# A change to a kernel

A Trainium2 kernel in Tile for eight cores. Each change is traced through the code before it is run; then its result is given, and at the end why.

## The inputs

From the reference program:

~~~python
kernel_name = 'mk_conv_preact_d4_conv_nchw2048_r4_1588b6'
~~~

The reference program's inputs, by name, type and shape, before any split over the cores:

~~~text
x: bfloat16 [4, 512, 16, 32]
L0_conv_gate_w: bfloat16 [8, 512]
L0_conv_w1: bfloat16 [8, 1024, 512]
L0_conv_w2: bfloat16 [8, 512, 1024]
L0_conv_w3: bfloat16 [8, 1024, 512]
L1_conv_w3: bfloat16 [512, 1, 3]
L1_conv_w7: bfloat16 [512, 1, 7]
L1_conv_w15: bfloat16 [512, 1, 15]
L1_conv_w_mix: bfloat16 [32, 96]
L2_conv_w3: bfloat16 [512, 1, 3]
L2_conv_w7: bfloat16 [512, 1, 7]
L2_conv_w15: bfloat16 [512, 1, 15]
L2_conv_w_mix: bfloat16 [32, 96]
L3_conv_w3: bfloat16 [512, 1, 3]
L3_conv_w7: bfloat16 [512, 1, 7]
L3_conv_w15: bfloat16 [512, 1, 15]
L3_conv_w_mix: bfloat16 [32, 96]
~~~

## The kernel

This version passes the check below.

~~~python
import contextlib
import numpy as np
import concourse.bass as bass
from concourse import mybir
BF = mybir.dt.bfloat16
F32 = mybir.dt.float32
I32 = mybir.dt.int32
U32 = mybir.dt.uint32
ALU = mybir.AluOpType
ACT = mybir.ActivationFunctionType
AX = mybir.AxisListType
GROUPS = [list(range(8))]
NT = 2048
D = 512
F = 1024
W = 96
TL = 32
HP = TL + 8 * W
TAPS = (3, 7, 15)
JB = (2, 3, 5)
JU = (6, 10, 18)
J4 = (8, 12, 20)
NN = 76
NH = 12
NTOK = 304
def input_shard_spec():
    return {}
def _consts():
    p = np.arange(128)
    cb = np.zeros((128, 512), np.float32)
    cb[:, 0:128] = np.eye(128)
    cb[:, 128:256] = (p[:, None] > p[None, :])
    cb[:, 256:384] = 1.0
    cb[:, 384:512] = p[None, :]
    cf = np.zeros((128, 136), np.float32)
    cf[:, 0:128] = (p[:, None] // 16 == p[None, :] // 16) / 16.0
    cf[:, 128:136] = np.arange(8)[None]
    return cb, cf
def kernel(tc, ins, outs, dbg=None):
    nc = tc.nc
    V, S, PE, GP, SY = nc.vector, nc.scalar, nc.tensor, nc.gpsimd, nc.sync
    xin = ins["x"][:, :, :, :].rearrange("b t h d -> (b t) (h d)")
    cbn, cfn = _consts()
    import ml_dtypes
    btab = nc.inline_tensor(cbn.astype(ml_dtypes.bfloat16), name="btab")
    ftab = nc.inline_tensor(cfn, name="ftab")
    hm = np.ones((8, 128, NN), np.float32)
    hm[0::2, :, 0:NH] = 0.0
    htab = nc.inline_tensor(hm.reshape(8, 128 * NN), name="htab")
    with contextlib.ExitStack() as es:
        cp = es.enter_context(tc.sbuf_pool(name="cp", bufs=1))
        wk = es.enter_context(tc.sbuf_pool(name="wk", bufs=2))
        ps = es.enter_context(tc.psum_pool(name="ps", bufs=2))
        pid_s = SY.partition_id()
        x_own = cp.tile([128, 3, D], BF, name="x_own")
        SY.dma_start(x_own[:, 1:3, :], xin[bass.ds(pid_s * 256, 256), :].rearrange("(b p) d -> p b d", p=128))
        cb = cp.tile([128, 512], BF, name="cb")
        S.dma_start(cb[:], btab[:, :])
        cf = cp.tile([128, 136], F32, name="cf")
        S.dma_start(cf[:], ftab[:, :])
        gate = cp.tile([8, D], BF, name="gate")
        SY.dma_start(gate[:], ins["L0_conv_gate_w"][:, :])
        ident, tri, ones, iot = (cb[:, 128 * i:128 * i + 128] for i in range(4))
        gsum = cf[:, 0:128]
        iota8 = cf[:, 128:136]
        mhalf = cp.tile([128, 4], F32, name="mhalf")
        GP.memset(mhalf[:], -0.5)
        onesn = cp.tile([128, 128], BF, name="onesn")
        GP.memset(onesn[:], 1.0 / 8192.0)
        epst = cp.tile([128, 1], F32, name="epst")
        GP.memset(epst[:], 1e-5)
        actw = wk.tile([128, 1], F32, name="actw")
        S.activation(out=actw[:], in_=mhalf[:, 0:1], func=ACT.Silu)
        w1r = cp.tile([128, 8, D], BF, name="w1r", tag="rawA")
        w32r = cp.tile([128, 2, 4096], BF, name="w32r", tag="rawBC")
        w3r = w32r[:, 0].rearrange("p (b d) -> p b d", b=8)
        w2r = w32r[:, 1].rearrange("p (b f) -> p b f", b=4)
        SY.dma_start(w1r[:], ins["L0_conv_w1"][bass.ds(pid_s, 1), :, :].rearrange("o (b p) d -> p (o b) d", p=128))
        SY.dma_start(x_own[:, 0, :], xin[bass.ds((pid_s * 256 + (NT - 128)) % NT, 128), :])
        SY.dma_start(w3r, ins["L0_conv_w3"][bass.ds(pid_s, 1), :, :].rearrange("o (b p) d -> p (o b) d", p=128))
        SY.dma_start(w2r, ins["L0_conv_w2"][bass.ds(pid_s, 1), :, :].rearrange("o (b p) f -> p (o b) f", p=128))
        wmix = cp.tile([32, 3, 96], BF, name="wmix")
        traw = cp.tile([128, 3, 100], BF, name="traw")
        ROFF = (0, 12, 40)
        SOFF = (0, 24, 64)
        for l in range(3):
            SY.dma_start(wmix[:, l, :], ins[f"L{l+1}_conv_w_mix"][:, :])
            for s, k in enumerate(TAPS):
                SY.dma_start(traw[:, l, ROFF[s]:ROFF[s] + 4 * k].rearrange("p (h k) -> p h k", k=k), ins[f"L{l+1}_conv_w{k}"][:, :, :].rearrange("(h p) o k -> p h (o k)", p=128))
        hmask = cp.tile([128, NN], F32, name="hmask")
        SY.dma_start(hmask[:], htab[bass.ds(pid_s, 1), :].rearrange("o (p f) -> (o p) f", p=128))
        gT = cp.tile([128, 4, 8], BF, name="gT")
        sg = cp.tile([128, 8], F32, name="sg")
        mrn = cp.tile([128, 3, 3], F32, name="mrn")
        Mk = cp.tile([128, 3, 8], BF, name="Mk")
        Wg = cp.tile([128, 3, 8], F32, name="Wg")
        def gating(bs, first):
            n = len(bs)
            sl_ = slice(bs[0], bs[0] + n)
            if first:
                gtp = ps.tile([128, 4, 8], BF, name="gtp", tag="sm")
                for c in range(4):
                    PE.transpose(gtp[:, c, :], gate[:, 128 * c:128 * c + 128], ident[0:8, 0:8])
            xtp = ps.tile([128, 8, 128], BF, name="xtp", tag="Y")
            for i, b in enumerate(bs):
                for c in range(4):
                    PE.transpose(xtp[:, i * 4 + c, :], x_own[:, b, 128 * c:128 * c + 128], ident)
            xT = wk.tile([128, 8, 128], BF, name="xT", bufs=1)
            S.copy(out=xT[:, 0:4 * n, :], in_=xtp[:, 0:4 * n, :])
            if first:
                S.copy(out=gT[:], in_=gtp[:])
            st6 = wk.tile([128, n, 6], F32, name=f"st6{n}", bufs=1)
            mv = wk.tile([128, n, 2], F32, name=f"mv{n}", bufs=1)
            for i, b in enumerate(bs):
                V.bn_stats(out=st6[:, i, :], in_=x_own[:, b, :])
                V.bn_aggr(out=mv[:, i, :], in_=st6[:, i, :])
            me = wk.tile([128, n, 2], F32, name=f"me{n}", bufs=1)
            V.tensor_copy(out=me[:, :, 0], in_=mv[:, :, 0])
            V.tensor_tensor(out=me[:, :, 1], in0=mv[:, :, 0], in1=mv[:, :, 0], op=ALU.mult)
            V.tensor_tensor(out=me[:, :, 1], in0=me[:, :, 1], in1=mv[:, :, 1], op=ALU.add)
            gps = ps.tile([128, 2 * n], F32, name="gps", tag="sm")
            PE.matmul(gps[:], lhsT=gsum, rhs=me[:].rearrange("p b k -> p (b k)"), start=True, stop=True)
            gm = wk.tile([128, n, 2], F32, name=f"gm{n}", bufs=1)
            V.tensor_copy(out=gm[:].rearrange("p b k -> p (b k)"), in_=gps[:])
            lg = ps.tile([128, 3, 8], F32, name="lg", tag="sm")
            for i in range(n):
                for c in range(4):
                    PE.matmul(lg[:, i, :], lhsT=xT[:, i * 4 + c, :], rhs=gT[:, c, :], start=(c == 0), stop=(c == 3))
            if first:
                for c in range(4):
                    PE.matmul(lg[:, 2, :], lhsT=ones, rhs=gT[:, c, :], start=(c == 0), stop=(c == 3))
                V.tensor_copy(out=sg[:], in_=lg[:, 2, :])
            V.tensor_scalar(out=mrn[:, sl_, 0], in0=gm[:, :, 0], scalar1=-1.0, scalar2=None, op0=ALU.mult)
            m8 = wk.tile([128, n, 8], F32, name=f"m8{n}", bufs=1)
            ix = wk.tile([128, n, 8], U32, name=f"ix{n}", bufs=1)
            lc = wk.tile([128, n, 8], F32, name=f"lc{n}", bufs=1)
            for i, b in enumerate(bs):
                V.scalar_tensor_tensor(out=lc[:, i, :], in0=sg[:], scalar=mrn[:, b, 0:1], in1=lg[:, i, :], op0=ALU.mult, op1=ALU.add)
            for i, b in enumerate(bs):
                V.max(out=m8[:, i, :], in_=lc[:, i, :])
            for i, b in enumerate(bs):
                V.max_index(out=ix[:, i, :], in_max=m8[:, i, :], in_values=lc[:, i, :])
            ixf = wk.tile([128, n, 2], F32, name=f"ixf{n}", bufs=1)
            V.tensor_copy(out=ixf[:], in_=ix[:, :, 0:2])
            tk = wk.tile([128, n, 2, 8], F32, name=f"tk{n}", bufs=1)
            V.tensor_tensor(out=tk[:], in0=iota8.unsqueeze(1).unsqueeze(1).broadcast_to([128, n, 2, 8]), in1=ixf[:].unsqueeze(3).broadcast_to([128, n, 2, 8]), op=ALU.is_equal)
            V.tensor_tensor(out=Mk[:, sl_, :], in0=tk[:, :, 0, :], in1=tk[:, :, 1, :], op=ALU.add)
            def rest():
                var = wk.tile([128, n], F32, name=f"var{n}", bufs=1)
                V.tensor_tensor(out=var[:], in0=gm[:, :, 0], in1=gm[:, :, 0], op=ALU.mult)
                V.scalar_tensor_tensor(out=var[:], in0=gm[:, :, 1], scalar=1e-5, in1=var[:], op0=ALU.add, op1=ALU.subtract)
                GP.tensor_tensor(out=mrn[:, sl_, 1], in0=var[:], in1=mhalf[:, 0:n], op=ALU.pow)
                V.tensor_tensor(out=mrn[:, sl_, 2], in0=mrn[:, sl_, 0], in1=mrn[:, sl_, 1], op=ALU.mult)
            def weights():
                dd = wk.tile([128, n], F32, name=f"dd{n}", bufs=1)
                V.tensor_tensor(out=dd[:], in0=m8[:, :, 0], in1=m8[:, :, 1], op=ALU.subtract)
                V.tensor_tensor(out=dd[:], in0=dd[:], in1=mrn[:, sl_, 1], op=ALU.mult)
                th = wk.tile([128, n], F32, name=f"th{n}", bufs=1)
                S.activation(out=th[:], in_=dd[:], func=ACT.Tanh, scale=0.5)
                gw = wk.tile([128, n, 2], F32, name=f"gw{n}", bufs=1)
                for k in range(2):
                    V.tensor_scalar(out=gw[:, :, k], in0=th[:], scalar1=0.5 - k, scalar2=0.5, op0=ALU.mult, op1=ALU.add)
                V.tensor_tensor(out=tk[:], in0=tk[:], in1=gw[:].unsqueeze(3).broadcast_to([128, n, 2, 8]), op=ALU.mult)
                V.tensor_tensor(out=Wg[:, sl_, :], in0=tk[:, :, 0, :], in1=tk[:, :, 1, :], op=ALU.add)
            return rest, weights
        rest0, weights0 = gating([1, 2], True)
        SC = ps.tile([128, 3, 8], F32, name="SC", tag="sm")
        PE.matmul(SC[:, 1:3, :], lhsT=tri, rhs=Mk[:, 1:3, :], start=True, stop=False, skip_group_check=True)
        PE.matmul(SC[:, 1, :], lhsT=ones, rhs=Mk[:, 2, :], start=False, stop=True, skip_group_check=True)
        sla = wk.tile([128, 2, 8], F32, name="sla", bufs=1)
        V.tensor_scalar(out=sla[:], in0=Mk[:, 1:3, :], scalar1=1000.0, scalar2=float(W - 1 - 1000), op0=ALU.mult, op1=ALU.add)
        rest0()
        sl2 = wk.tile([128, 16, 2], BF, name="sl2", bufs=1)
        V.tensor_tensor(out=sl2[:], in0=sla[:].rearrange("p b e -> p (b e)").unsqueeze(2).broadcast_to([128, 16, 2]), in1=SC[:, 1:3, :].rearrange("p b e -> p (b e)").unsqueeze(2).broadcast_to([128, 16, 2]), op=ALU.subtract)
        P = cp.tile([128, 2, 8, W], BF, name="P", tag="P")
        xn0 = cp.tile([128, 2, D], BF, name="xn0")
        for b in range(2):
            V.tensor_tensor(out=P[:, b].rearrange("p e (x y) -> p e x y", y=2),
                            in0=iot[:, 0:W].rearrange("p (x y) -> p x y", y=2).unsqueeze(1).broadcast_to([128, 8, W // 2, 2]),
                            in1=sl2[:, 8 * b:8 * b + 8, :].unsqueeze(2).broadcast_to([128, 8, W // 2, 2]), op=ALU.is_equal)
        for b in range(2):
            V.tensor_scalar(out=xn0[:, b, :], in0=x_own[:, 1 + b, :], scalar1=mrn[:, 1 + b, 1:2], scalar2=mrn[:, 1 + b, 2:3], op0=ALU.mult, op1=ALU.add)
        def evac(eng, out, in_):
            (S.copy if eng == "S" else V.tensor_copy)(out=out, in_=in_)
        xs = [cp.tile([128, 8, 2, W], BF, name=f"xs{z}", tag=f"xs{z}") for z in range(2)]
        xr = [cp.tile([128, 8, 2, W], BF, name=f"xr{z}", tag=f"xr{z}") for z in range(2)]
        with tc.collective(replica_groups=GROUPS, shared_outs=[xr[0][:], xr[1][:]], sems=2) as cc:
            incs = []
            for z in range(2):
                for ci in range(2):
                    c = 2 * z + ci
                    for eh in range(2):
                        dp = ps.tile([128, 4, W], F32, name="dp", tag="Y")
                        for b in range(2):
                            mmd = PE.matmul(dp[:].rearrange("p e w -> p (e w)"), lhsT=xn0[:, b, 128 * c:128 * c + 128], rhs=P[:, b, 4 * eh:4 * eh + 4, :].rearrange("p e w -> p (e w)"), start=(b == 0), stop=(b == 1))
                        evac("SV"[eh], xs[z][:, 4 * eh:4 * eh + 4, ci, :], dp[:])
                incs.append(cc.remote_dma_broadcast_einops(xr[z][:].rearrange("p s c w -> p s (c w)"), xs[z][:].rearrange("p s c w -> p s (c w)"), remote_sem=cc.sems[z], rearrange="R P S F -> S P R F"))
            for z in range(2):
                cc.wait_inc(cc.sems[z], incs[z], acquire=[xr[z][:]])
        w1T = cp.tile([128, 4, F], BF, name="w1T", tag="w1T")
        w3T = cp.tile([128, 4, F], BF, name="w3T", tag="w3T")
        w2T = cp.tile([128, 8, D], BF, name="w2T")
        for wr, wT in ((w1r[:], w1T), (w3r, w3T)):
            for c2 in range(2):
                tp = ps.tile([128, 2, 1024], BF, name="tpw", tag="A")
                for c in range(2):
                    for fb in range(8):
                        PE.transpose(tp[:, c, 128 * fb:128 * fb + 128], wr[:, fb, 128 * (2 * c2 + c):128 * (2 * c2 + c) + 128], ident)
                    evac("SV"[c], wT[:, 2 * c2 + c, :], tp[:, c, :])
        for f2 in range(2):
            tp = ps.tile([128, 2, 1024], BF, name="tpw", tag="A")
            for f in range(4):
                for db in range(4):
                    PE.transpose(tp[:, f // 2, 512 * (f % 2) + 128 * db:512 * (f % 2) + 128 * db + 128], w2r[:, db, 128 * (4 * f2 + f):128 * (4 * f2 + f) + 128], ident)
            for c in range(2):
                evac("SV"[c], w2T[:, 4 * f2 + 2 * c:4 * f2 + 2 * c + 2, :].rearrange("p f d -> p (f d)"), tp[:, c, :])
        RP = cp.tile([128, 4, 3, 136], BF, name="RP", tag="hT")
        GP.memset(RP[:], 0.0)
        for b in range(4):
            for s, K in enumerate(TAPS):
                GP.tensor_copy(out=RP[:, b, :, SOFF[s]:SOFF[s] + 4 * JU[s]].rearrange("p l (h u) -> p l h u", u=JU[s])[:, :, :, b:b + K],
                               in_=traw[:, :, ROFF[s]:ROFF[s] + 4 * K].rearrange("p l (h k) -> p l h k", k=K))
        wsel = cp.tile([128, 4, 408, 2], BF, name="wsel")
        for h2 in range(2):
            tp = ps.tile([128, 2, 512], F32, name="tapp", tag="A")
            for h1 in range(2):
                h4 = 2 * h2 + h1
                for b in range(4):
                    PE.matmul(tp[32 * b:32 * b + 32, h1, 0:408], lhsT=ident[:, 32 * h4:32 * h4 + 32], rhs=RP[:, b].rearrange("p l n -> p (l n)"), start=True, stop=True, skip_group_check=True)
                S.copy(out=wsel[:, h4], in_=tp[:, h1, 0:408].unsqueeze(2).broadcast_to([128, 408, 2]))
        wmT = cp.tile([128, 3, 3, 32], BF, name="wmT")
        mp = ps.tile([128, 9, 32], F32, name="mp", tag="sm")
        for i in range(9):
            for b in range(4):
                PE.matmul(mp[32 * b:32 * b + 32, i, :], lhsT=wmix[:, i // 3, 32 * (i % 3):32 * (i % 3) + 32], rhs=ident[0:32, 0:32], start=(i == 0), stop=(i == 8), skip_group_check=True)
        S.copy(out=wmT[:].rearrange("p l i c -> p (l i) c"), in_=mp[:])
        rest1, weights1 = gating([0], False)
        rest1()
        PE.matmul(SC[:, 0, :], lhsT=tri, rhs=Mk[:, 0, :], start=True, stop=True, skip_group_check=True)
        rel = cp.tile([128, 3, 8], F32, name="rel")
        for b0, b1, k in ((0, 1, TL - 1), (1, 3, TL + W - 1)):
            V.tensor_scalar(out=rel[:, b0:b1, :], in0=SC[:, b0:b1, :], scalar1=-1.0, scalar2=float(k), op0=ALU.mult, op1=ALU.add)
        weights0()
        weights1()
        yr2 = cp.tile([128, 2, 8, 256], BF, name="yr2", tag="rawA")
        yr = [yr2[:, z] for z in range(2)]
        ys = cp.tile([128, 2, 8, 256], BF, name="ys", tag="w1T")
        Sel = cp.tile([128, 8, NTOK], BF, name="Sel", tag="Sel")
        def sel_piece(b, e4):
            tp = ps.tile([128, 4, 128], BF, name="tp", tag="Y")
            for k in range(4):
                e = e4 * 4 + k
                sT = wk.tile([128, 128], BF, name="sT", bufs=4)
                V.tensor_scalar(out=sT[:], in0=iot, scalar1=rel[:, b, e:e + 1], scalar2=Wg[:, b, e:e + 1], op0=ALU.is_equal, op1=ALU.mult)
                PE.transpose(tp[:, k, :], sT[:], ident)
            if b == 0:
                evac("SV"[e4], Sel[:, e4 * 4:e4 * 4 + 4, 0:48], tp[:, :, 80:128])
            else:
                evac("SV"[e4], Sel[:, e4 * 4:e4 * 4 + 4, 128 * b - 80:128 * b + 48], tp[:])
        hT = cp.tile([128, 8, HP], BF, name="hT", tag="hT")
        GP.memset(hT[:, :, 0:TL], 0.0)
        HC = 4 * W
        for f in range(8):
            for hh in range(2):
                pp = ps.tile([128, 2, 512], F32, name="pp", tag="A")
                for i, wT in enumerate((w1T, w3T)):
                    for c in range(4):
                        PE.matmul(pp[:, i, 0:HC].rearrange("p (s w) -> p s w", w=W), lhsT=wT[:, c, 128 * f:128 * f + 128], rhs=xr[c // 2][:, 4 * hh:4 * hh + 4, c % 2, :], start=(c == 0), stop=(c == 3))
                sl = wk.tile([128, HC], BF, name="sl", bufs=3)
                S.activation(out=sl[:], in_=pp[:, 0, 0:HC], func=ACT.Silu)
                V.tensor_tensor(out=hT[:, f, TL + hh * HC:TL + hh * HC + HC], in0=sl[:], in1=pp[:, 1, 0:HC], op=ALU.mult)
            if f >= 2:
                sel_piece((f - 2) // 2, (f - 2) % 2)
        with tc.collective(replica_groups=GROUPS, shared_outs=[yr2[:]], sems=2) as cc:
            incs = []
            for z in range(2):
                for d2 in range(4):
                    yp = ps.tile([128, 2, 256], F32, name="yp", tag="Y")
                    for k in range(2):
                        d = 2 * d2 + k
                        for f in range(8):
                            PE.matmul(yp[:, k, :], lhsT=hT[:, f, W * d:W * d + 128], rhs=w2T[:, f, 256 * z:256 * z + 256], start=(f == 0), stop=(f == 7))
                    evac("SV"[d2 % 2], ys[:, z, 2 * d2:2 * d2 + 2, :], yp[:])
                incs.append(cc.remote_dma_broadcast_einops(yr[z], ys[:, z], remote_sem=cc.sems[z], rearrange="R P S F -> S P R F"))
            for z in range(2):
                cc.wait_inc(cc.sems[z], incs[z], acquire=[yr[z]])
        S.activation(out=actw[:], in_=hT[:, 7, 0:1], func=ACT.Sqrt, scale=0.0)
        cv5 = cp.tile([128, 5, 16, NN], BF, name="cv5", tag="hT")
        xb = cp.tile([128, 16, NN], BF, name="xb0", tag="P")
        sq = cv5[:, 4]
        stp = ps.tile([128, 2, NN], F32, name="stp", tag="sm")
        def stats(stp, xb, h0, h1, n0, first, last):
            S.activation(out=sq[:, h0:h1, n0:], in_=xb[:, h0:h1, n0:], func=ACT.Square)
            for h in range(h0, h1):
                PE.matmul(stp[:, 0, n0:], lhsT=onesn[:], rhs=xb[:, h, n0:], start=(first and h == h0), stop=False, skip_group_check=True)
            for h in range(h0, h1):
                PE.matmul(stp[:, 1, n0:], lhsT=onesn[:], rhs=sq[:, h, n0:], start=False, stop=(last and h == h1 - 1), skip_group_check=True)
        for z in range(2):
            cpt = ps.tile([128, 2, 512], F32, name="cpt", tag="A")
            for ci in range(2):
                cc_ = slice(128 * (2 * z + ci), 128 * (2 * z + ci) + 128)
                PE.matmul(cpt[:, ci, 0:48], lhsT=x_own[:, 0, cc_], rhs=ident[:, 80:128], start=True, stop=False, skip_group_check=True)
                for b in range(2):
                    PE.matmul(cpt[:, ci, 48 + 128 * b:176 + 128 * b], lhsT=x_own[:, 1 + b, cc_], rhs=ident, start=False, stop=False, skip_group_check=True)
            for ci in range(2):
                for e in range(8):
                    PE.matmul(cpt[:, ci, 0:NTOK], lhsT=yr[z][:, e, 128 * ci:128 * ci + 128], rhs=Sel[:, e, :], start=False, stop=(e == 7), skip_group_check=True)
            for a in range(4):
                q = 3 - a
                for hh in range(4):
                    evac("SVV"[(a * 4 + hh) % 3], xb[32 * q:32 * q + 32, 8 * z + hh:8 * z + 8:4, :], cpt[32 * hh:32 * hh + 32, :, a:NTOK:4])
            stats(stp, xb, 8 * z, 8 * z + 8, 0, z == 0, z == 1)
        if dbg is not None:
            SY.dma_start(dbg["x1"][:, :], xb[:].rearrange("p h n -> p (h n)"))
        Ts = {}
        TAGS = {(1, 0): "w3T", (1, 1): "w2T", (2, 0): "xs0", (2, 1): "w1T", (2, 2): "rawBC"}
        def build_T(l, eng, s):
            T = cp.tile([128, 16, J4[s], 32], BF, name=f"T{l}{s}", tag=TAGS.get((l, s), f"T{l}{s}"))
            Ts[l, s] = T
            GP.memset(T[:, :, 0:2, :], 0.0)
            for h in range(16):
                    r = (16 * s + h) % 3
                    eng.tensor_tensor(out=T[:, h, 2:, :].rearrange("p u (x y) -> p u x y", y=2),
                                      in0=wsel[:, h % 4, l * 136 + SOFF[s] + (h // 4) * JU[s]:l * 136 + SOFF[s] + (h // 4 + 1) * JU[s], :].unsqueeze(2).broadcast_to([128, JU[s], 16, 2]),
                                      in1=wmT[:, l, r, :].rearrange("p (x y) -> p x y", y=2).unsqueeze(1).broadcast_to([128, JU[s], 16, 2]), op=ALU.mult)
        for l, eng in ((0, V), (1, V), (2, GP)):
            for s in ((2, 0, 1) if l != 0 else (0, 1, 2)):
                build_T(l, eng, s)
        for l in range(3):
            n0 = 4 * l
            nw = NN - n0
            ng = 19 - l
            red = wk.tile([128, 2, 19], F32, name="red")
            V.tensor_reduce(out=red[:, :, l:], in_=stp[:, :, n0:].rearrange("p k (g f) -> p k g f", f=4), axis=AX.X, op=ALU.add)
            m2 = wk.tile([128, 19], F32, name="m2")
            V.tensor_tensor(out=m2[:, l:], in0=red[:, 0, l:], in1=red[:, 0, l:], op=ALU.mult)
            vv = wk.tile([128, 19], F32, name="vv")
            V.tensor_tensor(out=vv[:, l:], in0=red[:, 1, l:], in1=m2[:, l:], op=ALU.subtract)
            rn = wk.tile([128, 19], F32, name="rn")
            S.activation(out=vv[:, l:], in_=vv[:, l:], func=ACT.Sqrt, bias=epst[:])
            V.reciprocal(out=rn[:, l:], in_=vv[:, l:])
            re = wk.tile([128, 2, 19, 4], BF, name="re")
            V.tensor_tensor(out=re[:, 0, l:, :], in0=hmask[:].rearrange("p (g f) -> p g f", f=4)[:, l:, :], in1=rn[:, l:].unsqueeze(2).broadcast_to([128, ng, 4]), op=ALU.mult)
            V.scalar_tensor_tensor(out=re[:, 1, l:, :], in0=red[:, 0, l:].unsqueeze(2).broadcast_to([128, ng, 4]), scalar=-1.0, in1=re[:, 0, l:, :], op0=ALU.mult, op1=ALU.mult)
            ref = re[:].rearrange("p k g f -> p k (g f)")
            xn = cv5[:, 2 + l % 2]
            for g in range(4):
                hs = slice(4 * g, 4 * g + 4)
                V.tensor_tensor(out=xn[:, hs, n0:], in0=xb[:, hs, n0:], in1=ref[:, 0, n0:].unsqueeze(1).broadcast_to([128, 4, nw]), op=ALU.mult)
                V.tensor_tensor(out=xn[:, hs, n0:], in0=xn[:, hs, n0:], in1=ref[:, 1, n0:].unsqueeze(1).broadcast_to([128, 4, nw]), op=ALU.add)
            n1 = n0 + 4
            if l < 2:
                xb2 = cv5[:, l]
                stp = ps.tile([128, 2, NN], F32, name="stp", tag="sm")
            else:
                xb2 = cp.tile([128, 16, NN], BF, name="xb3", tag="xr0")[:]
            for g in range(4):
                if g % 2 == 0:
                    cv = ps.tile([128, 2, 512], F32, name="cv", tag="A")
                cvg = cv[:, g % 2, 0:4 * NN].rearrange("p (h n) -> p h n", n=NN)
                first = True
                for hh in range(4):
                    h = 4 * g + hh
                    o = cvg[:, hh, n1:]
                    for i3 in range(3):
                        i_ = 3 * h + i3
                        s, hs = i_ // 16, i_ % 16
                        J = JB[s]
                        Th = Ts[l, s][:, hs, :, :].rearrange("p u d -> p (u d)")
                        for j in range(J):
                            jj = J - 1 - j
                            rhs = xn[:, hs, n1 - j:NN - j]
                            PE.matmul(o, lhsT=Th[:, 128 * jj:128 * jj + 128], rhs=rhs, start=first, stop=(hh == 3 and i3 == 2 and jj == 0), skip_group_check=True)
                            first = False
                V.tensor_tensor(out=xb2[:, 4 * g:4 * g + 4, n1:], in0=cvg[:, :, n1:], in1=xb[:, 4 * g:4 * g + 4, n1:], op=ALU.add)
                if l < 2:
                    stats(stp, xb2, 4 * g, 4 * g + 4, n1, g == 0, g == 3)
            xb = xb2
            if dbg is not None:
                GP.memset(xb2[:, :, 0:n1], 0.0)
                SY.dma_start(dbg[f"x{l+2}"][:, :], xb2.rearrange("p h n -> p (h n)"))
        of = outs[0][:, :, :, :].rearrange("b t h d -> (b t) (h d)").rearrange("(s n a) c -> n s a c", s=8, a=4)
        fo2 = cp.tile([64, 2, 4, 8, 32], BF, name="fo2", tag="Sel")
        fin = [cp.tile([64, 8, 4, 256], BF, name=f"fin{z}", tag=("T01", "w3T")[z]) for z in range(2)]
        with tc.collective(replica_groups=GROUPS, shared_outs=[fin[0][:], fin[1][:]], sems=2) as cc:
            for z in range(2):
                tp = ps.tile([64, 8, 128], BF, name="tpo", tag="Y")
                for k in range(8):
                    PE.transpose(tp[:, k, :], xb[:, 8 * z + k, NH:], ident)
                fo = fo2[:, z]
                for a in range(4):
                    evac("SV"[a % 2], fo[:, a], tp[:, :, 32 * (3 - a):32 * (3 - a) + 32])
                inc = cc.remote_dma_broadcast_einops(fin[z][:].rearrange("p s a c -> p s (a c)"), fo.rearrange("p a h d -> p (a h d)"), remote_sem=cc.sems[z], repeat="R p f -> S p R f")
                cc.wait_inc(cc.sems[z], inc, acquire=[fin[z][:]])
                for s8 in range(8):
                    (SY, S)[s8 % 2].dma_start(of[:, s8, :, 256 * z:256 * z + 256], fin[z][:, s8])
~~~

## The check

Each version is built for the chip and then run in the instruction-level simulator with its race detector on. The run must end, and the outputs must be finite and agree with the reference within bounds. A version can fail by a data race, a semaphore race, a deadlock, NaN or inf, wrong values, a read of memory that it has not written, or a refusal by the build. The simulator fills memory that was never written with NaN and refuses most reads of bytes that still belong to an earlier tile. Tile gives a tile its slot at its first write; tiles of one tag take their slots in the order in which the code first writes them, while other ready work may be reordered; a deadlock over slots is found when the kernel is built.

## Change 1, to the kernel above

~~~diff
--- before.py
+++ after.py
@@ -52,6 +52,10 @@
         wk = es.enter_context(tc.sbuf_pool(name="wk", bufs=2))
         ps = es.enter_context(tc.psum_pool(name="ps", bufs=2))
         pid_s = SY.partition_id()
+        ET = mybir.EngineType
+        es.enter_context(tc.manual_schedule(engines={ET.PE, ET.Activation, ET.DVE, ET.Pool, ET.SP}))
+        def evac(eng, out, in_):
+            (S.copy if eng == "S" else V.tensor_copy)(out=out, in_=in_)
         x_own = cp.tile([128, 3, D], BF, name="x_own")
         SY.dma_start(x_own[:, 1:3, :], xin[bass.ds(pid_s * 256, 256), :].rearrange("(b p) d -> p b d", p=128))
         cb = cp.tile([128, 512], BF, name="cb")
@@ -76,9 +80,9 @@
         w3r = w32r[:, 0].rearrange("p (b d) -> p b d", b=8)
         w2r = w32r[:, 1].rearrange("p (b f) -> p b f", b=4)
         SY.dma_start(w1r[:], ins["L0_conv_w1"][bass.ds(pid_s, 1), :, :].rearrange("o (b p) d -> p (o b) d", p=128))
-        SY.dma_start(x_own[:, 0, :], xin[bass.ds((pid_s * 256 + (NT - 128)) % NT, 128), :])
+        XH = lambda: SY.dma_start(x_own[:, 0, :], xin[bass.ds((pid_s * 256 + (NT - 128)) % NT, 128), :])
+        XH()
         SY.dma_start(w3r, ins["L0_conv_w3"][bass.ds(pid_s, 1), :, :].rearrange("o (b p) d -> p (o b) d", p=128))
-        SY.dma_start(w2r, ins["L0_conv_w2"][bass.ds(pid_s, 1), :, :].rearrange("o (b p) f -> p (o b) f", p=128))
         wmix = cp.tile([32, 3, 96], BF, name="wmix")
         traw = cp.tile([128, 3, 100], BF, name="traw")
         ROFF = (0, 12, 40)
@@ -87,6 +91,7 @@
             SY.dma_start(wmix[:, l, :], ins[f"L{l+1}_conv_w_mix"][:, :])
             for s, k in enumerate(TAPS):
                 SY.dma_start(traw[:, l, ROFF[s]:ROFF[s] + 4 * k].rearrange("p (h k) -> p h k", k=k), ins[f"L{l+1}_conv_w{k}"][:, :, :].rearrange("(h p) o k -> p h (o k)", p=128))
+        SY.dma_start(w2r, ins["L0_conv_w2"][bass.ds(pid_s, 1), :, :].rearrange("o (b p) f -> p (o b) f", p=128))
         hmask = cp.tile([128, NN], F32, name="hmask")
         SY.dma_start(hmask[:], htab[bass.ds(pid_s, 1), :].rearrange("o (p f) -> (o p) f", p=128))
         gT = cp.tile([128, 4, 8], BF, name="gT")
@@ -164,6 +169,26 @@
                 V.tensor_tensor(out=Wg[:, sl_, :], in0=tk[:, :, 0, :], in1=tk[:, :, 1, :], op=ALU.add)
             return rest, weights
         rest0, weights0 = gating([1, 2], True)
+        w1T = cp.tile([128, 4, F], BF, name="w1T", tag="w1T")
+        w3T = cp.tile([128, 4, F], BF, name="w3T", tag="w3T")
+        w2T = cp.tile([128, 8, D], BF, name="w2T", tag="w2T")
+        def wtile(wr, c2):
+            tp = ps.tile([128, 2, 1024], BF, name="tpw", tag="A")
+            for c in range(2):
+                for fb in range(8):
+                    PE.transpose(tp[:, c, 128 * fb:128 * fb + 128], wr[:, fb, 128 * (2 * c2 + c):128 * (2 * c2 + c) + 128], ident)
+            return tp
+        def wevac(wT, c2, tp, engs):
+            for c in range(2):
+                evac(engs[c], wT[:, 2 * c2 + c, :], tp[:, c, :])
+        def w2piece(i):
+            tp = ps.tile([128, 1024], BF, name="tpw2", tag="Y")
+            for f in range(2):
+                for db in range(4):
+                    PE.transpose(tp[:, 512 * f + 128 * db:512 * f + 128 * db + 128], w2r[:, db, 128 * (2 * i + f):128 * (2 * i + f) + 128], ident)
+            S.copy(out=w2T[:, 2 * i:2 * i + 2, :].rearrange("p f d -> p (f d)"), in_=tp[:])
+        tpa = wtile(w1r[:], 0)
+        wevac(w1T, 0, tpa, "SS")
         SC = ps.tile([128, 3, 8], F32, name="SC", tag="sm")
         PE.matmul(SC[:, 1:3, :], lhsT=tri, rhs=Mk[:, 1:3, :], start=True, stop=False, skip_group_check=True)
         PE.matmul(SC[:, 1, :], lhsT=ones, rhs=Mk[:, 2, :], start=False, stop=True, skip_group_check=True)
@@ -180,8 +205,7 @@
                             in1=sl2[:, 8 * b:8 * b + 8, :].unsqueeze(2).broadcast_to([128, 8, W // 2, 2]), op=ALU.is_equal)
         for b in range(2):
             V.tensor_scalar(out=xn0[:, b, :], in0=x_own[:, 1 + b, :], scalar1=mrn[:, 1 + b, 1:2], scalar2=mrn[:, 1 + b, 2:3], op0=ALU.mult, op1=ALU.add)
-        def evac(eng, out, in_):
-            (S.copy if eng == "S" else V.tensor_copy)(out=out, in_=in_)
+        tpb = wtile(w1r[:], 1)
         xs = [cp.tile([128, 8, 2, W], BF, name=f"xs{z}", tag=f"xs{z}") for z in range(2)]
         xr = [cp.tile([128, 8, 2, W], BF, name=f"xr{z}", tag=f"xr{z}") for z in range(2)]
         with tc.collective(replica_groups=GROUPS, shared_outs=[xr[0][:], xr[1][:]], sems=2) as cc:
@@ -197,51 +221,36 @@
                 incs.append(cc.remote_dma_broadcast_einops(xr[z][:].rearrange("p s c w -> p s (c w)"), xs[z][:].rearrange("p s c w -> p s (c w)"), remote_sem=cc.sems[z], rearrange="R P S F -> S P R F"))
             for z in range(2):
                 cc.wait_inc(cc.sems[z], incs[z], acquire=[xr[z][:]])
-        w1T = cp.tile([128, 4, F], BF, name="w1T", tag="w1T")
-        w3T = cp.tile([128, 4, F], BF, name="w3T", tag="w3T")
-        w2T = cp.tile([128, 8, D], BF, name="w2T")
-        for wr, wT in ((w1r[:], w1T), (w3r, w3T)):
-            for c2 in range(2):
-                tp = ps.tile([128, 2, 1024], BF, name="tpw", tag="A")
-                for c in range(2):
-                    for fb in range(8):
-                        PE.transpose(tp[:, c, 128 * fb:128 * fb + 128], wr[:, fb, 128 * (2 * c2 + c):128 * (2 * c2 + c) + 128], ident)
-                    evac("SV"[c], wT[:, 2 * c2 + c, :], tp[:, c, :])
-        for f2 in range(2):
-            tp = ps.tile([128, 2, 1024], BF, name="tpw", tag="A")
-            for f in range(4):
-                for db in range(4):
-                    PE.transpose(tp[:, f // 2, 512 * (f % 2) + 128 * db:512 * (f % 2) + 128 * db + 128], w2r[:, db, 128 * (4 * f2 + f):128 * (4 * f2 + f) + 128], ident)
-            for c in range(2):
-                evac("SV"[c], w2T[:, 4 * f2 + 2 * c:4 * f2 + 2 * c + 2, :].rearrange("p f d -> p (f d)"), tp[:, c, :])
-        RP = cp.tile([128, 4, 3, 136], BF, name="RP", tag="hT")
+        wevac(w1T, 1, tpb, "SV")
+        for c2 in range(2):
+            wevac(w3T, c2, wtile(w3r, c2), "SV")
+        RP = cp.tile([128, 4, 3, 136], BF, name="RP")
         GP.memset(RP[:], 0.0)
         for b in range(4):
             for s, K in enumerate(TAPS):
                 GP.tensor_copy(out=RP[:, b, :, SOFF[s]:SOFF[s] + 4 * JU[s]].rearrange("p l (h u) -> p l h u", u=JU[s])[:, :, :, b:b + K],
                                in_=traw[:, :, ROFF[s]:ROFF[s] + 4 * K].rearrange("p l (h k) -> p l h k", k=K))
         wsel = cp.tile([128, 4, 408, 2], BF, name="wsel")
-        for h2 in range(2):
-            tp = ps.tile([128, 2, 512], F32, name="tapp", tag="A")
-            for h1 in range(2):
-                h4 = 2 * h2 + h1
-                for b in range(4):
-                    PE.matmul(tp[32 * b:32 * b + 32, h1, 0:408], lhsT=ident[:, 32 * h4:32 * h4 + 32], rhs=RP[:, b].rearrange("p l n -> p (l n)"), start=True, stop=True, skip_group_check=True)
-                S.copy(out=wsel[:, h4], in_=tp[:, h1, 0:408].unsqueeze(2).broadcast_to([128, 408, 2]))
+        def taps(h4):
+            tp = ps.tile([128, 512], F32, name="tapp", tag="Y")
+            for b in range(4):
+                PE.matmul(tp[32 * b:32 * b + 32, 0:408], lhsT=ident[:, 32 * h4:32 * h4 + 32], rhs=RP[:, b].rearrange("p l n -> p (l n)"), start=True, stop=True, skip_group_check=True)
+            S.copy(out=wsel[:, h4], in_=tp[:, 0:408].unsqueeze(2).broadcast_to([128, 408, 2]))
         wmT = cp.tile([128, 3, 3, 32], BF, name="wmT")
         mp = ps.tile([128, 9, 32], F32, name="mp", tag="sm")
         for i in range(9):
             for b in range(4):
                 PE.matmul(mp[32 * b:32 * b + 32, i, :], lhsT=wmix[:, i // 3, 32 * (i % 3):32 * (i % 3) + 32], rhs=ident[0:32, 0:32], start=(i == 0), stop=(i == 8), skip_group_check=True)
         S.copy(out=wmT[:].rearrange("p l i c -> p (l i) c"), in_=mp[:])
-        rest1, weights1 = gating([0], False)
-        rest1()
-        PE.matmul(SC[:, 0, :], lhsT=tri, rhs=Mk[:, 0, :], start=True, stop=True, skip_group_check=True)
         rel = cp.tile([128, 3, 8], F32, name="rel")
-        for b0, b1, k in ((0, 1, TL - 1), (1, 3, TL + W - 1)):
-            V.tensor_scalar(out=rel[:, b0:b1, :], in0=SC[:, b0:b1, :], scalar1=-1.0, scalar2=float(k), op0=ALU.mult, op1=ALU.add)
-        weights0()
-        weights1()
+        def halo_gating():
+            rest1, weights1 = gating([0], False)
+            rest1()
+            PE.matmul(SC[:, 0, :], lhsT=tri, rhs=Mk[:, 0, :], start=True, stop=True, skip_group_check=True)
+            for b0, b1, k in ((0, 1, TL - 1), (1, 3, TL + W - 1)):
+                V.tensor_scalar(out=rel[:, b0:b1, :], in0=SC[:, b0:b1, :], scalar1=-1.0, scalar2=float(k), op0=ALU.mult, op1=ALU.add)
+            weights0()
+            weights1()
         yr2 = cp.tile([128, 2, 8, 256], BF, name="yr2", tag="rawA")
         yr = [yr2[:, z] for z in range(2)]
         ys = cp.tile([128, 2, 8, 256], BF, name="ys", tag="w1T")
@@ -257,9 +266,52 @@
                 evac("SV"[e4], Sel[:, e4 * 4:e4 * 4 + 4, 0:48], tp[:, :, 80:128])
             else:
                 evac("SV"[e4], Sel[:, e4 * 4:e4 * 4 + 4, 128 * b - 80:128 * b + 48], tp[:])
+        cch = tc.collective(replica_groups=GROUPS, shared_outs=[yr2[:]], sems=2)
+        ccy = cch.__enter__()
+        Ts = {}
+        TAGS = {(1, 0): "w3T", (1, 1): "w2T", (2, 0): "xs0", (2, 1): "w1T", (2, 2): "rawBC"}
+        def t_chunks(l, eng, s):
+            T = cp.tile([128, 16, J4[s], 32], BF, name=f"T{l}{s}", tag=TAGS.get((l, s), f"T{l}{s}"))
+            Ts[l, s] = T
+            (V if eng is V else GP).memset(T[:, :, 0:2, :], 0.0)
+            for h in range(16):
+                r = (16 * s + h) % 3
+                o0 = l * 136 + SOFF[s] + (h // 4) * JU[s]
+                eng.tensor_tensor(out=T[:, h, 2:, :].rearrange("p u (x y) -> p u x y", y=2),
+                                  in0=wsel[:, h % 4, o0:o0 + JU[s], :].unsqueeze(2).broadcast_to([128, JU[s], 16, 2]),
+                                  in1=wmT[:, l, r, :].rearrange("p (x y) -> p x y", y=2).unsqueeze(1).broadcast_to([128, JU[s], 16, 2]), op=ALU.mult)
+                yield 0.04 + 0.0176 * JU[s]
+        def all_chunks(lst):
+            for l, s in lst:
+                yield from t_chunks(l, V, s)
+        chunks = all_chunks([(0, 2), (0, 1), (0, 0), (1, 2)])
+        def fill(us):
+            while us > 0:
+                c = next(chunks, None)
+                if c is None:
+                    return
+                us -= c
         hT = cp.tile([128, 8, HP], BF, name="hT", tag="hT")
         GP.memset(hT[:, :, 0:TL], 0.0)
         HC = 4 * W
+        def extra(i):
+            if i == 1:
+                taps(0)
+                taps(1)
+            elif i == 3:
+                taps(2)
+                taps(3)
+                list(t_chunks(2, GP, 2))
+            elif i == 5:
+                halo_gating()
+            elif i in (7, 8, 9, 10):
+                w2piece(i - 7)
+                fill(0.5)
+            elif i == 11:
+                sel_piece(0, 0)
+                sel_piece(0, 1)
+            elif i in (12, 13, 14, 15):
+                sel_piece(1 + (i - 12) // 2, i % 2)
         for f in range(8):
             for hh in range(2):
                 pp = ps.tile([128, 2, 512], F32, name="pp", tag="A")
@@ -269,9 +321,10 @@
                 sl = wk.tile([128, HC], BF, name="sl", bufs=3)
                 S.activation(out=sl[:], in_=pp[:, 0, 0:HC], func=ACT.Silu)
                 V.tensor_tensor(out=hT[:, f, TL + hh * HC:TL + hh * HC + HC], in0=sl[:], in1=pp[:, 1, 0:HC], op=ALU.mult)
-            if f >= 2:
-                sel_piece((f - 2) // 2, (f - 2) % 2)
-        with tc.collective(replica_groups=GROUPS, shared_outs=[yr2[:]], sems=2) as cc:
+                if hh == 1 or f >= 4:
+                    extra(2 * f + hh)
+        if True:
+            cc = ccy
             incs = []
             for z in range(2):
                 for d2 in range(4):
@@ -280,52 +333,57 @@
                         d = 2 * d2 + k
                         for f in range(8):
                             PE.matmul(yp[:, k, :], lhsT=hT[:, f, W * d:W * d + 128], rhs=w2T[:, f, 256 * z:256 * z + 256], start=(f == 0), stop=(f == 7))
-                    evac("SV"[d2 % 2], ys[:, z, 2 * d2:2 * d2 + 2, :], yp[:])
+                    evac("S", ys[:, z, 2 * d2:2 * d2 + 2, :], yp[:])
+                    fill(1.6)
                 incs.append(cc.remote_dma_broadcast_einops(yr[z], ys[:, z], remote_sem=cc.sems[z], rearrange="R P S F -> S P R F"))
             for z in range(2):
                 cc.wait_inc(cc.sems[z], incs[z], acquire=[yr[z]])
+            list(t_chunks(2, GP, 0))
+        cch.__exit__(None, None, None)
+        fill(99)
+        list(t_chunks(1, V, 0))
         S.activation(out=actw[:], in_=hT[:, 7, 0:1], func=ACT.Sqrt, scale=0.0)
         cv5 = cp.tile([128, 5, 16, NN], BF, name="cv5", tag="hT")
         xb = cp.tile([128, 16, NN], BF, name="xb0", tag="P")
         sq = cv5[:, 4]
         stp = ps.tile([128, 2, NN], F32, name="stp", tag="sm")
+        def square(xb, h0, h1, n0):
+            S.activation(out=sq[:, h0:h1, n0:], in_=xb[:, h0:h1, n0:], func=ACT.Square)
         def stats(stp, xb, h0, h1, n0, first, last):
-            S.activation(out=sq[:, h0:h1, n0:], in_=xb[:, h0:h1, n0:], func=ACT.Square)
             for h in range(h0, h1):
                 PE.matmul(stp[:, 0, n0:], lhsT=onesn[:], rhs=xb[:, h, n0:], start=(first and h == h0), stop=False, skip_group_check=True)
             for h in range(h0, h1):
                 PE.matmul(stp[:, 1, n0:], lhsT=onesn[:], rhs=sq[:, h, n0:], start=False, stop=(last and h == h1 - 1), skip_group_check=True)
+        cpts = []
         for z in range(2):
             cpt = ps.tile([128, 2, 512], F32, name="cpt", tag="A")
+            cpts.append(cpt)
             for ci in range(2):
                 cc_ = slice(128 * (2 * z + ci), 128 * (2 * z + ci) + 128)
                 PE.matmul(cpt[:, ci, 0:48], lhsT=x_own[:, 0, cc_], rhs=ident[:, 80:128], start=True, stop=False, skip_group_check=True)
                 for b in range(2):
                     PE.matmul(cpt[:, ci, 48 + 128 * b:176 + 128 * b], lhsT=x_own[:, 1 + b, cc_], rhs=ident, start=False, stop=False, skip_group_check=True)
+        for z in range(2):
             for ci in range(2):
                 for e in range(8):
-                    PE.matmul(cpt[:, ci, 0:NTOK], lhsT=yr[z][:, e, 128 * ci:128 * ci + 128], rhs=Sel[:, e, :], start=False, stop=(e == 7), skip_group_check=True)
+                    PE.matmul(cpts[z][:, ci, 0:NTOK], lhsT=yr[z][:, e, 128 * ci:128 * ci + 128], rhs=Sel[:, e, :], start=False, stop=(e == 7), skip_group_check=True)
+        for z in range(2):
             for a in range(4):
                 q = 3 - a
                 for hh in range(4):
-                    evac("SVV"[(a * 4 + hh) % 3], xb[32 * q:32 * q + 32, 8 * z + hh:8 * z + 8:4, :], cpt[32 * hh:32 * hh + 32, :, a:NTOK:4])
+                    evac("SVV"[(a * 4 + hh) % 3], xb[32 * q:32 * q + 32, 8 * z + hh:8 * z + 8:4, :], cpts[z][32 * hh:32 * hh + 32, :, a:NTOK:4])
+            square(xb, 8 * z, 8 * z + 8, 0)
             stats(stp, xb, 8 * z, 8 * z + 8, 0, z == 0, z == 1)
+        list(t_chunks(2, GP, 1))
         if dbg is not None:
             SY.dma_start(dbg["x1"][:, :], xb[:].rearrange("p h n -> p (h n)"))
-        Ts = {}
-        TAGS = {(1, 0): "w3T", (1, 1): "w2T", (2, 0): "xs0", (2, 1): "w1T", (2, 2): "rawBC"}
-        def build_T(l, eng, s):
-            T = cp.tile([128, 16, J4[s], 32], BF, name=f"T{l}{s}", tag=TAGS.get((l, s), f"T{l}{s}"))
-            Ts[l, s] = T
-            GP.memset(T[:, :, 0:2, :], 0.0)
-            for h in range(16):
-                    r = (16 * s + h) % 3
-                    eng.tensor_tensor(out=T[:, h, 2:, :].rearrange("p u (x y) -> p u x y", y=2),
-                                      in0=wsel[:, h % 4, l * 136 + SOFF[s] + (h // 4) * JU[s]:l * 136 + SOFF[s] + (h // 4 + 1) * JU[s], :].unsqueeze(2).broadcast_to([128, JU[s], 16, 2]),
-                                      in1=wmT[:, l, r, :].rearrange("p (x y) -> p x y", y=2).unsqueeze(1).broadcast_to([128, JU[s], 16, 2]), op=ALU.mult)
-        for l, eng in ((0, V), (1, V), (2, GP)):
-            for s in ((2, 0, 1) if l != 0 else (0, 1, 2)):
-                build_T(l, eng, s)
+        chunks2 = t_chunks(1, V, 1)
+        def fill2(us):
+            while us > 0:
+                c = next(chunks2, None)
+                if c is None:
+                    return
+                us -= c
         for l in range(3):
             n0 = 4 * l
             nw = NN - n0
@@ -348,6 +406,8 @@
                 hs = slice(4 * g, 4 * g + 4)
                 V.tensor_tensor(out=xn[:, hs, n0:], in0=xb[:, hs, n0:], in1=ref[:, 0, n0:].unsqueeze(1).broadcast_to([128, 4, nw]), op=ALU.mult)
                 V.tensor_tensor(out=xn[:, hs, n0:], in0=xn[:, hs, n0:], in1=ref[:, 1, n0:].unsqueeze(1).broadcast_to([128, 4, nw]), op=ALU.add)
+            if l == 1:
+                fill2(99)
             n1 = n0 + 4
             if l < 2:
                 xb2 = cv5[:, l]
@@ -374,7 +434,13 @@
                             first = False
                 V.tensor_tensor(out=xb2[:, 4 * g:4 * g + 4, n1:], in0=cvg[:, :, n1:], in1=xb[:, 4 * g:4 * g + 4, n1:], op=ALU.add)
                 if l < 2:
-                    stats(stp, xb2, 4 * g, 4 * g + 4, n1, g == 0, g == 3)
+                    square(xb2, 4 * g, 4 * g + 4, n1)
+                    if g:
+                        stats(stp, xb2, 4 * g - 4, 4 * g, n1, g == 1, False)
+                    if g == 3:
+                        stats(stp, xb2, 12, 16, n1, False, True)
+                if l == 0:
+                    fill2(1.0)
             xb = xb2
             if dbg is not None:
                 GP.memset(xb2[:, :, 0:n1], 0.0)
~~~

### Trace

1. The diff, hunk by hunk.
 - `tc.manual_schedule(engines={PE, Activation, DVE, Pool, SP})` is entered, and `evac` moves up.
 - The halo load of `x_own[:, 0]` becomes `XH()`, called in the same place. The `w2r` load moves after the tap loads.
 - `w1T`, `w3T`, `w2T`, `wtile`, `wevac` and `w2piece` are defined early. `tpa` (tag A) is transposed and evacuated before `SC`, and `tpb` is transposed before the first collective.
 - `RP` gets its own tag. `taps` and `w2piece` use PSUM tag Y. The halo gating becomes a function.
 - The second collective is entered early. `t_chunks` replaces `build_T`, and `extra(i)` spreads work over the 16 half-steps of the `hT` loop.
 - `yp` is evacuated by ScalarE only, with `fill(1.6)` between. T20 and T10 are built around the end of the collective.
 - The two `cpt` tiles are seeded first, and `square` is split from `stats`. T21 and T11 move, and `stats` is delayed by one group.

2. Space. PSUM tag A is 2 slots of 2 banks; Y holds 2 KiB tiles (`tpw2` is 1024 x 2 B, `tapp` 512 x 4 B), so 2 banks; sm takes 2. That makes 8 of 8 banks. In SBUF, `RP` adds 4 x 3 x 136 x 2 = 3264 B. In SBUF the large tags (rawBC 20480, T02 20480, T12 20480, T01 16384, w3T 16384, hT 12800, w2T and w1T at 12288 each, and the rest) come to about 194 KB, and `wk` adds about 8 KB. That is near 202,000 B of the roughly 212,992 B the Trainium skill's SBUF page gives as usable. It fits, with about 11 KB spare.

3. Early transposes. Could `tpb` hold tag A for ever? `tpa` is evacuated by "SS" at once and `tpb` takes the other slot. The first `w3T` tile takes `tpa`'s slot, and the second needs `tpb`'s slot. `wevac(w1T, 1, tpb, "SV")` stands before that on both S and V, after `dp` evacuations that need only `tpb`'s predecessors on PE. No cycle there. `w1r` is written by its DMA before its first transpose.

4. sm order: `gtp`, `gps`, `lg`, `SC`, `mp`, then `gps`, `lg` of the halo gating. `SC` stays live until `rel` reads it. `mp`, `gps` and `lg` pass through the other slot, each freed by a copy or by `lc` ahead of the next writer. `SC[:, 0, :]` with `start=True` clears the bank's bits, but the data in columns 1 and 2 stays, as the PSUM page states; no later accumulation touches those columns. This closes.

5. Tag rawBC. Its tiles are `w32r` and T22, with one buffer (`cp` has bufs=1). `w2r = w32r[:, 1]` is a view of `w32r`. Who reads it last? `w2piece(i)`, by `PE.transpose(... w2r[:, db, ...])`, called in `elif i in (7, 8, 9, 10)`. Who first writes T22? `list(t_chunks(2, GP, 2))` in `elif i == 3`, through `GP.memset(T[:, :, 0:2, :], 0.0)`. So T22's first write is written before four reads of the tile whose slot it needs. In the kernel before the change every `w2r` transpose stood ahead of every `build_T`. The question is whether other engines can reach `w2piece(3)` while Pool waits.

6. Pool's queue. Pool is in the manual set, so its instructions keep code order: `RP` copies, hT memset, then at i=3 the T22 memset and 16 multiplies. Next comes the halo gating's `GP.tensor_tensor(out=mrn[:, sl_, 1], ..., op=ALU.pow)` at i=5. The Trainium skill calls this queue strict FIFO, so the `pow` sits behind a memset waiting for `w32r`'s release.

7. VectorE by hand. Half-steps 0 to 5 multiply into `hT` normally. At i=5, `halo_gating()` runs `gating([0], False)` through `Mk`, then `rest1()`: two `var` operations, then `V.tensor_tensor(out=mrn[:, sl_, 2], in0=mrn[:, sl_, 0], in1=mrn[:, sl_, 1], ...)`. That last one reads what the `pow` writes, so V stops there. The multiply of half-step 6 is behind it in the FIFO.

8. ScalarE by hand. Its halo `xT` copy needs only PE, so it completes. `weights0()` issues `S.activation(out=th[:], in_=dd[:], func=ACT.Tanh)`, and `dd` is produced on V after `rest1`, so S stops at Tanh. The Silu of half-step 6 is behind it.

9. PE by hand. `SC[:, 0, :]` needs only `Mk`, which was done before the stop. Half-step 6 writes `pp` into the slot freed by 4, and half-step 7 into the slot freed by 5. `w2piece(0)` then writes a Y tile, whose slot is available because the `tapp` and `xtp` copies on S precede Tanh. Half-step 8 writes a third `pp` in tag A and needs the slot of half-step 6. That release depends on the Silu of S and the multiply of V, both stopped. PE halts before `w2piece(1)`, `w2piece(2)` and `w2piece(3)`.

10. The circle: Pool's T22 memset waits for `w32r`'s last reader `w2piece(3)`; PE waits for `pp` of half-step 6; that waits for V at `mrn[..., 2]`; V waits for the `pow` on Pool; the `pow` waits behind the memset. Could a smaller release open it? `w3r` is finished, but `w32r` is a single tile and its release depends on all its accessors. Could the `pow` overtake? Only if Pool were reordered, which the manual list excludes. The finding does not depend on timing.

11. Remaining tags, briefly. T20 in xs0 follows the first collective's send of `xs[0]`. T21 in w1T follows `ys`. T10 in w3T follows the last `w3T` matmul, and T11 in w2T follows the `yp` matmuls. `yr2` in rawA follows the `w1r` transposes. In the layer loop `stats` for group g-1 runs after `square` of that group, and g == 3 closes the last. None shows another order reversal.

12. Weighing. The rawBC cycle holds on every schedule and is met while the kernel is built, before any values exist. The other places close. The forecast is a deadlock over the rawBC slot, between Pool's T22 build at i=3 and PE's `w2piece` reads from i=7 on.

Verdict before the run: it deadlocks (chance of passing: 4 in 100).

### Result

The version deadlocked.

~~~text
concourse.bass_interp.DeadlockException: Deadlock detected!
Tile T22_484 (needed by I-485, InstMemset from kernel.py::276) is waiting for a slot of tag 'rawBC' of pool 'cp' (bufs=1); all of that tag's slots are held by w32r_124.
Tile pp_628 (needed by I-629, InstMatmult from kernel.py::320) is waiting for a slot of tag 'A' of pool 'ps' (bufs=2); all of that tag's slots are held by pp_590, pp_602.
If the tiles on a line above must be live at the same time, raise bufs= for their tag or give some of them another tag.
Core 0, ins I-486, InstTensorTensor from kernel.py::280 deadlocked waiting for instruction I-485, InstMemset from kernel.py::276 to start in instruction I-486
Core 0, ins I-487, InstTensorTensor from kernel.py::280 deadlocked waiting for instruction I-486, InstTensorTensor from kernel.py::280 to start in instruction I-487
Core 0, ins I-488, InstTensorTensor from kernel.py::280 deadlocked waiting for instruction I-487, InstTensorTensor from kernel.py::280 to start in instruction I-488
Core 0, ins I-495, InstTensorTensor from kernel.py::280 deadlocked wait
~~~

## Trying a fix

Steps 5 to 10 found it. T22_484 is the tile of step 5, its memset I-485 waits for w32r_124, and pp_628 is the half-step 8 tile of step 9, held off by pp_590 and pp_602. T22's build has to follow w2piece(3), so it moves from i == 3 to i == 11.

~~~diff
--- before.py
+++ after.py
@@ -302,5 +302,4 @@
                 taps(2)
                 taps(3)
-                list(t_chunks(2, GP, 2))
             elif i == 5:
                 halo_gating()
@@ -309,4 +308,5 @@
                 fill(0.5)
             elif i == 11:
+                list(t_chunks(2, GP, 2))
                 sel_piece(0, 0)
                 sel_piece(0, 1)
~~~

At i == 11 all four w2piece calls are already issued, and the halo pow stands ahead of the T22 memset on Pool, so V, S and PE can reach the last read of w2r. No tile, tag or byte is added. The sends of the second collective follow T22's 17 Pool instructions, which depend on nothing sent later. The remaining risk is a race or order fault in the early-entered collective that the build deadlock hid. Chance of passing: 84 in 100.

The patched version passed the check.

The patched version passed, and it cures the fault: the order in which the work is issued has changed, and no check is quieted. It was not run on a chip. The T22 build now comes after the halo `pow`. The end of `i == 10`, behind `w2piece(3)`, would do by the same reasoning. The pass proves no hunk of the change by itself.

## Why change 1 failed

The rule is Tile's: a slot is given at first write, and the tile that held it must first be released by all its accessors. `manual_schedule` then keeps each listed engine in code order, so work queued behind that write on its own engine cannot help to free the slot. Before the change, every `w2r` transpose stood ahead of every `build_T`, and that order protected the slot.

On a chip. The build stops while the instructions are being ordered, so no program exists and nothing reaches a chip.

The trace in hindsight. The forecast before the run was right, and steps 5 to 10 decided it. One count is false: step 5 has T22 written "before four reads of the tile"; there are four `w2piece` calls with 2 x 4 transposes each, so 32 reads. Step 3 also errs where it says the `dp` evacuations need only `tpb`'s predecessors on PE: the `dp` matmuls are written behind `tpb`'s transposes there. They do not wait for `tpb`'s release, so its finding of no cycle stands. The patched version bears out the findings of steps 2, 3, 4 and 11 for the check, since it keeps their lines.

To carry over. When a change moves a tile's first write earlier under a fixed per-engine order, list every access still to come of the tile whose slot it needs. Then check whether any of those accesses stands behind that write on the same engine, or depends, directly or through other engines, on something that does.
